# A change to a kernel

A Trainium2 kernel in Tile for eight cores. Each change is traced through the code before it is run; then its result is given, and at the end why.

## The inputs

From the reference program:

~~~python
kernel_name = 'mk_conv_preact_d2_conv_nhwc256_r2_291665'
_drawn_inputs = setup_float32
def setup_float32(seed: int=0):
    np.random.seed(seed)
    _w = jnp.asarray
    def _rec_inputs():
        import jax
        import jax.numpy as jnp
        _gk = jax.random.key(0)
        x = 7.22e-05 + 1 * jax.random.normal(jax.random.fold_in(_gk, 1), (32, 32, 32, 128), jnp.float32)
        return x
    x = _rec_inputs()
    def _L0_conv_setup():
        import jax, jax.numpy as jnp
        import numpy as np
        B, V, H, CIN, S = (32, 32, 32, 128, 128)
        key = jax.random.key(0)
        k1, k2 = jax.random.split(key)
        x = jax.random.normal(k1, (B, V, H, CIN), dtype=jnp.float32)
        accumulators = jax.random.uniform(k2, (V, H, CIN, S), dtype=jnp.float32, minval=0.1, maxval=1.1)
        return {'x': x, 'accumulators': accumulators}
    _L0_conv_all = _L0_conv_setup()
    _L0_conv_in = {k: v for k, v in _L0_conv_all.items() if k in ('accumulators',)}
    del _L0_conv_all
    def _L1_conv_setup():
        import jax, jax.numpy as jnp
        import numpy as np
        NEG_SLOPE = 0.01
        LN_EPS = 1e-05
        L2_EPS = 1e-12
        key = jax.random.key(0)
        ks = jax.random.split(key, 8)
        B, T, N, C = (16, 32, 32, 128)
        local_feat = jax.random.normal(ks[0], (B, T, N, C), dtype=jnp.float32)
        global_feat = jax.random.normal(ks[1], (B, C), dtype=jnp.float32)
        pos = jax.random.normal(ks[2], (B, T * N, 3), dtype=jnp.float32)
        adj_w = jax.random.normal(ks[3], (C, C), dtype=jnp.float32) * (1.0 / np.sqrt(C))
        affine_w = jax.random.normal(ks[4], (C, C), dtype=jnp.float32) * np.sqrt(2.0 / C)
        affine_b = jnp.zeros((C,), dtype=jnp.float32)
        ln_g = jnp.ones((C,), dtype=jnp.float32)
        ln_b = jnp.zeros((C,), dtype=jnp.float32)
        return {'local_feat': local_feat, 'global_feat': global_feat, 'pos': pos, 'adj_w': adj_w, 'affine_w': affine_w, 'affine_b': affine_b, 'ln_g': ln_g, 'ln_b': ln_b}
    _L1_conv_all = _L1_conv_setup()
    _L1_conv_in = {k: v for k, v in _L1_conv_all.items() if k in ('global_feat', 'pos', 'adj_w', 'affine_w', 'affine_b', 'ln_g', 'ln_b')}
    del _L1_conv_all
    return {'x': x, 'L0_conv_accumulators': _L0_conv_in['accumulators'], 'L1_conv_global_feat': _L1_conv_in['global_feat'], 'L1_conv_pos': _L1_conv_in['pos'], 'L1_conv_adj_w': _L1_conv_in['adj_w'], 'L1_conv_affine_w': _L1_conv_in['affine_w'], 'L1_conv_affine_b': _L1_conv_in['affine_b'], 'L1_conv_ln_g': _L1_conv_in['ln_g'], 'L1_conv_ln_b': _L1_conv_in['ln_b']}
def setup_float32(seed=0):
    import zlib
    import numpy as np
    out = dict(_drawn_inputs(seed))
    spreads = {'L1_conv_affine_b': (0.0, 0.1), 'L1_conv_ln_g': (1.0, 0.2), 'L1_conv_ln_b': (0.0, 0.1)}
    factors = {}
    for name, (base, spread) in spreads.items():
        noise = np.random.default_rng([zlib.crc32(name.encode()), seed]).standard_normal(out[name].shape)
        drawn = base * np.exp(spread * noise) if base else spread * noise
        out[name] = jnp.asarray(drawn.astype(out[name].dtype))
    for name, factor in factors.items():
        out[name] = (out[name] * factor).astype(out[name].dtype)
    return out
def setup_inputs():
    return {k: jnp.asarray(v).astype(jnp.bfloat16) for k, v in setup_float32(0).items()}
~~~

## The kernel

This version passes the check below. Lines that stand in the diff are not repeated here, as marked.

~~~python
import numpy as np
from concourse import mybir
import concourse.bass as bass
from concourse.libnrt import PhysicalAddress
from concourse.replica_groups import get_dma_mask_from_physical, logical_to_physical_core_id
BF = mybir.dt.bfloat16
F = mybir.dt.float32
ALU = mybir.AluOpType
ACT = mybir.ActivationFunctionType
AX = mybir.AxisListType
ENG = mybir.EngineType
G8 = [list(range(8))]
LN2 = 0.6931471805599453
def input_shard_spec():
    a = ("core_a", "core_b", "hbm")
    return {
        "x": (None, a, None, None),
        "L0_conv_accumulators": (a, None, None, None),
    }
def kernel(tc, ins, outs):
    nc = tc.nc
    x_d = ins["x"][:, :, :, :]
    acc_d = ins["L0_conv_accumulators"][:, :, :, :]
    out_d = outs[0][:, :, :, :].rearrange("b h w c -> (b h w) c")
    pid = nc.sync.partition_id()
    nc.scalar.preload_act_table_set("natural_log_exp_and_others")
    from contextlib import ExitStack
    es = ExitStack()
    with es:
# ... lines 30 to 40 stand in the diff
        vecs = const.tile([128, 3, 128], BF, name="vecs")
        nc.scalar.dma_start(out=W[:], in_=ins["L1_conv_adj_w"][:, :])
        nc.scalar.dma_start(out=Aw[:], in_=ins["L1_conv_affine_w"][:, :])
# ... lines 44 to 52 stand in the diff
                                pattern=[[-1, 128]], channel_multiplier=1)
        def block_ones(t, cols, step_p, step_c, width, val):
            nc.gpsimd.memset(t, val)
            nc.gpsimd.affine_select(out=t, in_=t, compare_op=ALU.is_ge, fill=0.0, base=0,
                                    pattern=[[-step_c, cols]], channel_multiplier=step_p)
            nc.gpsimd.affine_select(out=t, in_=t, compare_op=ALU.is_ge, fill=0.0, base=width - 1,
                                    pattern=[[step_c, cols]], channel_multiplier=-step_p)
        bsel = const.tile([128, 32], BF, name="bsel")
        block_ones(bsel[:], 32, 1, 4, 4, 2.0 ** -12)
        bselT = const.tile([32, 128], F, name="bselT")
        nc.gpsimd.memset(bselT[:], 1.0)
        nc.gpsimd.affine_select(out=bselT[:], in_=bselT[:], compare_op=ALU.is_ge, fill=0.0, base=0,
                                pattern=[[1, 128]], channel_multiplier=-4)
        nc.gpsimd.affine_select(out=bselT[:], in_=bselT[:], compare_op=ALU.is_ge, fill=0.0, base=3,
                                pattern=[[-1, 128]], channel_multiplier=4)
        gavg = const.tile([128, 32, 4], F, name="gavg")
        nc.gpsimd.memset(gavg[:], 0.25)
        nc.gpsimd.affine_select(out=gavg[:], in_=gavg[:], compare_op=ALU.is_ge, fill=0.0, base=0,
                                pattern=[[-4, 32], [0, 4]], channel_multiplier=1)
        nc.gpsimd.affine_select(out=gavg[:], in_=gavg[:], compare_op=ALU.is_ge, fill=0.0, base=3,
                                pattern=[[4, 32], [0, 4]], channel_multiplier=-1)
        ones = const.tile([128, 1], BF, name="ones")
        nc.gpsimd.memset(ones[:], 1.0)
        rnb = const.tile([128, 1], F, name="rnb")
        nc.gpsimd.memset(rnb[:], 20 * LN2)
# ... lines 78 to 86 stand in the diff
        rhs2 = const.tile([128, 256], BF, name="rhs2")
        bcB = const.tile([128, 2, 128], BF, name="bcB")
        hs = [main.tile([128, 8, 129], BF, name="hs%d" % i) for i in range(2)]
        for t in hs:
            nc.gpsimd.memset(t[:, :, 128:129], 1.0)
        ps0 = tc.psum_pool(name="ps0", bufs=1)
        with ps0 as ps:
            awt = ps.tile([128, 128], BF, name="awt")
            nc.tensor.transpose(awt[:], Aw[:], ident[:])
            am = const.tile([128, 1], F, name="am")
            nc.vector.tensor_reduce(am[:], awt[:], axis=AX.X, op=ALU.add)
            nc.vector.tensor_scalar(am[:], am[:], 1.0 / 128, None, op0=ALU.mult)
            nc.vector.tensor_scalar(rhs2[:, 0:128], awt[:], am[:], None, op0=ALU.subtract)
            nc.vector.tensor_copy(rhs2[:, 128:256], W[:])
            bm = const.tile([128, 1], F, name="bm")
            nc.vector.tensor_reduce(bm[:], vecs[:, 0, :], axis=AX.X, op=ALU.add)
            nc.vector.tensor_scalar(bm[:], bm[:], 1.0 / 128, None, op0=ALU.mult)
# ... lines 104 to 128 stand in the diff
            tmp = const.tile([32, 32], F, name="tmp")
            nc.vector.tensor_tensor(tmp[:], mv[:, 0:32], mv[:, 0:32], op=ALU.mult)
            nc.vector.tensor_tensor(tmp[:], mv[:, 32:64], tmp[:], op=ALU.subtract)
            nc.vector.tensor_scalar(tmp[:], tmp[:], 0.0, 1e-5, op0=ALU.max, op1=ALU.add)
            nc.scalar.activation(tmp[:], tmp[:], ACT.Ln)
            nc.scalar.activation(ss[:, 0:32], tmp[:], ACT.Exp, scale=-0.5)
            nc.vector.scalar_tensor_tensor(ss[:, 32:64], mv[:, 0:32], -1.0, ss[:, 0:32], op0=ALU.mult, op1=ALU.mult)
            sse = ps.tile([128, 64], F, name="sse")
            nc.tensor.matmul(sse[:], lhsT=bselT[:], rhs=ss[:], start=True, stop=True)
            ssc = const.tile([128, 2, 32], BF, name="ssc")
            nc.vector.tensor_copy(ssc[:], sse.rearrange("p (t g) -> p t g", t=2))
            ssx = const.tile([128, 2, 128], BF, name="ssx")
            nc.vector.tensor_copy(ssx.rearrange("p t (g i) -> p (t g) i", i=4),
                                  ssc.rearrange("p t (g i) -> p (t g) i", i=1).broadcast_to([128, 64, 4]))
            nc.vector.tensor_tensor(xm[:], xm[:], ssc[:, 0:1, :].broadcast_to([128, 32, 32]), op=ALU.mult)
            nc.vector.tensor_tensor(xm[:], xm[:], ssc[:, 1:2, :].broadcast_to([128, 32, 32]), op=ALU.add)
            mx = const.tile([128, 128], BF, name="mx")
            nc.gpsimd.memset(mx[:, 32:128], 0.0)
            nc.vector.tensor_reduce(mx[:, 0:32], xm[:], axis=AX.X, op=ALU.max)
            mtp = ps.tile([128, 128], BF, name="mtp")
            nc.tensor.transpose(mtp[:], mx[:], ident[:])
            mT = const.tile([128, 128], BF, name="mT")
            mTn = const.tile([128, 2, 128], BF, name="mTn")
            nc.vector.tensor_copy(mT[:], mtp[:])
# ... lines 153 to 241 stand in the diff
                nc.vector.tensor_scalar(rn[:, 0], nq[:], 1e-24, None, op0=ALU.max)
# ... lines 243 to 315 stand in the diff
~~~

## The check

Each version is built for the chip and then run in the instruction-level simulator with its race detector on. The run must end, and the outputs must be finite and agree with the reference within bounds. A version can fail by a data race, a semaphore race, a deadlock, NaN or inf, wrong values, a read of memory that it has not written, or a refusal by the build. The simulator fills memory that was never written with NaN and refuses most reads of bytes that still belong to an earlier tile. Tile gives a tile its slot at its first write; tiles of one tag take their slots in the order in which the code first writes them, while other ready work may be reordered; a deadlock over slots is found when the kernel is built.

## Change 1, to the kernel above

~~~diff
--- before.py
+++ after.py
@@ -30,11 +30,12 @@
         const = es.enter_context(tc.sbuf_pool(name="const", bufs=1))
         main = es.enter_context(tc.sbuf_pool(name="main", bufs=1))
         work = es.enter_context(tc.sbuf_pool(name="work", bufs=2))
+        epool = es.enter_context(tc.sbuf_pool(name="epool", bufs=4))
         xt = main.tile([128, 32, 128], BF, name="xt")
         xv = x_d.rearrange("b v h c -> (b v) h c")
         for k in range(4):
             nc.sync.dma_start(out=xt[:, 8 * k:8 * k + 8, :], in_=xv[:, 8 * k:8 * k + 8, :])
-        accv = acc_d.rearrange("v (q two) (k j) s -> two k v q (j s)", two=2, j=2)
+        accv = acc_d.rearrange("v (q two) (k j) s -> (two k) v q (j s)", two=2, j=2)
         acc = [main.tile([128, 4, 4, 256], BF, name="acc%d" % i) for i in range(4)]
         W = const.tile([128, 128], BF, name="W")
         Aw = const.tile([128, 128], BF, name="Aw")
@@ -44,9 +45,8 @@
         for i, n in enumerate(("L1_conv_affine_b", "L1_conv_ln_g", "L1_conv_ln_b")):
             nc.scalar.dma_start(out=vecs[:, i, :], in_=ins[n][:].partition_broadcast(128))
         for i in range(4):
-            for tw in range(2):
-                for v in range(4):
-                    nc.sync.dma_start(out=acc[i][64 * tw:64 * tw + 64, v], in_=accv[tw, :, v, 4 * i:4 * i + 4])
+            for v in range(4):
+                nc.sync.dma_start(out=acc[i][:, v], in_=accv[:, v, 4 * i:4 * i + 4])
         ident = const.tile([128, 128], BF, name="ident")
         nc.gpsimd.memset(ident[:], 0.0)
         nc.gpsimd.affine_select(out=ident[:], in_=ident[:], compare_op=ALU.not_equal, fill=1.0, base=0,
@@ -78,9 +78,7 @@
         sb_ = const.tile([128, 1], F, name="sb_")
         nc.gpsimd.memset(sb_[:], -12 * LN2)
         esel = const.tile([128, 32, 64], BF, name="esel")
-        nc.gpsimd.memset(esel[:], 0.0)
-        nc.gpsimd.affine_select(out=esel[:], in_=esel[:], compare_op=ALU.not_equal, fill=1.0, base=0,
-                                pattern=[[-1, 32], [0, 64]], channel_multiplier=1)
+        nc.gpsimd.tensor_copy(esel[:], ident[:, 0:32].rearrange("p (h o) -> p h o", o=1).broadcast_to([128, 32, 64]))
         e_t = [main.tile([128, 4, 4, 33], BF, name="e%d" % i) for i in range(3)]
         for t in e_t:
             nc.gpsimd.memset(t[:, :, :, 32:33], 1.0)
@@ -104,25 +102,32 @@
             for i in range(2):
                 nc.vector.tensor_scalar(bcB[:, i, :], vecs[:, 0, :], bm[:], None, op0=ALU.subtract)
             x2 = main.tile([128, 32, 128], BF, name="x2")
-            s1 = ps.tile([32, 512], F, name="s1")
-            s2 = ps.tile([32, 512], F, name="s2")
+            s1 = ps.tile([32, 2, 128], F, name="s1")
+            s2 = ps.tile([32, 2, 128], F, name="s2")
             xm = main.tile([128, 32, 32], BF, name="xm")
-            for k in range(8):
-                xk = xt[:, 4 * k:4 * k + 4, :]
-                nc.tensor.matmul(s1[:], lhsT=bsel[:], rhs=xk, start=(k == 0), stop=(k == 7))
-                nc.vector.tensor_tensor(x2[:, 4 * k:4 * k + 4, :], xk, xk, op=ALU.mult)
-                nc.tensor.matmul(s2[:], lhsT=bsel[:], rhs=x2[:, 4 * k:4 * k + 4, :], start=(k == 0), stop=(k == 7))
+            xm1 = main.tile([128, 32, 32, 2], BF, name="xm1")
+            for k in range(4):
+                xk = xt[:, 8 * k:8 * k + 8, :]
+                x2k = x2[:, 8 * k:8 * k + 8, :]
+                nc.vector.tensor_tensor(x2k, xk, xk, op=ALU.mult)
+                for h in range(8):
+                    f = dict(start=(k == 0 and h == 0), stop=(k == 3 and h == 7), skip_group_check=True)
+                    nc.tensor.matmul(s1[:, 0], lhsT=bsel[:], rhs=xt[:, 8 * k + h], **f)
+                for h in range(8):
+                    f = dict(start=(k == 0 and h == 0), stop=(k == 3 and h == 7), skip_group_check=True)
+                    nc.tensor.matmul(s2[:, 0], lhsT=bsel[:], rhs=x2[:, 8 * k + h], **f)
             st = const.tile([32, 64], F, name="st")
-            nc.vector.tensor_reduce(st[:, 0:32], s1.rearrange("b (h g i) -> b g h i", h=4, i=4), axis=AX.XY, op=ALU.add)
-            nc.vector.tensor_reduce(st[:, 32:64], s2.rearrange("b (h g i) -> b g h i", h=4, i=4), axis=AX.XY, op=ALU.add)
+            nc.vector.tensor_reduce(st[:, 0:32], s1[:, 0].rearrange("b (g i) -> b g i", i=4), axis=AX.X, op=ALU.add)
+            nc.vector.tensor_reduce(st[:, 32:64], s2[:, 0].rearrange("b (g i) -> b g i", i=4), axis=AX.X, op=ALU.add)
             sg = const.tile([32, 8, 64], F, name="sg")
             with tc.collective(replica_groups=G8, shared_outs=[sg[:]], sems=1) as cc:
                 inc = cc.remote_dma_broadcast_einops(sg[:], st[:], remote_sem=cc.sems[0], repeat="R p f -> S p R f")
                 cc.wait_inc(cc.sems[0], inc, acquire=[sg[:]])
-            for k in range(4):
-                nc.vector.tensor_reduce(xm[:, 8 * k:8 * k + 8, :],
-                                        xt[:, 8 * k:8 * k + 8, :].rearrange("p h (g i) -> p h g i", i=4),
-                                        axis=AX.X, op=ALU.max)
+            for k in range(2):
+                xk = xt[:, 16 * k:16 * k + 16, :].rearrange("p h (g i) -> p (h g) i", i=4)
+                xmk = xm1[:, 16 * k:16 * k + 16].rearrange("p h g i -> p (h g) i")
+                nc.vector.tensor_tensor(xmk, xk[:, :, 0:2], xk[:, :, 2:4], op=ALU.max)
+                nc.vector.tensor_tensor(xm[:, 16 * k:16 * k + 16].rearrange("p h g -> p (h g)"), xmk[:, :, 0], xmk[:, :, 1], op=ALU.max)
             mv = const.tile([32, 64], F, name="mv")
             nc.vector.tensor_reduce(mv[:], sg.rearrange("b r f -> b f r"), axis=AX.X, op=ALU.add)
             ss = const.tile([32, 64], F, name="ss")
@@ -153,89 +158,117 @@
             for j in range(2):
                 nc.vector.tensor_scalar(mTn[:, j, :], mtp[:], -1.0, None, op0=ALU.mult)
         xs = x2
-        Y = [main.tile([128, 8, 128], BF, name="Y%d" % i) for i in range(4)]
+        Y = main.tile([128, 4, 8, 128], BF, name="Y")
         x1 = [main.tile([128, 8, 128], BF, name="x1_%d" % i) for i in range(4)]
-        with tc.collective(replica_groups=G8, shared_outs=[t[:] for t in Y], sems=4) as cc, \
+        bst = main.tile([128, 4, 4, 6], F, name="bst")
+        def bn(b, ch):
+            nc.vector.bn_stats(bst[:, b, ch, :], Y[:, ch].rearrange("p r (b f) -> p r b f", b=4)[:, :, b, :])
+        with tc.collective(replica_groups=G8, shared_outs=[Y[:]], sems=4) as cc, \
                 tc.psum_pool(name="psL0", bufs=2, reuse_waits="tile") as ps:
+            def l0_exp(u):
+                ch, u2 = divmod(u, 2)
+                if u2 == 0:
+                    sl = slice(8 * ch, 8 * ch + 8)
+                    nc.vector.tensor_tensor(xs[:, sl, :], xt[:, sl, :], ssx[:, 0:1, :].broadcast_to([128, 8, 128]), op=ALU.mult)
+                    nc.vector.tensor_tensor(xs[:, sl, :], xs[:, sl, :], ssx[:, 1:2, :].broadcast_to([128, 8, 128]), op=ALU.add)
+                et = e_t[u % 3]
+                yp = ps.tile([128, 2, 2, 128], F, name="yp")
+                for q in range(2):
+                    h0 = 4 * u + 2 * q
+                    nc.tensor.matmul(yp[:, q], lhsT=esel[:, h0:h0 + 2, :].rearrange("p h k -> p (h k)"), rhs=mTn[:],
+                                     start=(q == 0), stop=False, skip_group_check=True)
+                    for j in range(2):
+                        nc.tensor.matmul(yp[:, q, j], lhsT=xs[:, h0:h0 + 2, :].rearrange("p h (k j) -> p j (h k)", j=2)[:, j],
+                                         rhs=ident[:], start=False, stop=True, skip_group_check=True)
+                nc.scalar.activation(et.rearrange("p a v b -> p a b v")[:, :, 0:32, :],
+                                     yp.rearrange("p q j (b v) -> p (q j) b v", v=4), ACT.Exp)
+            def l0_out(u):
+                ch, u2 = divmod(u, 2)
+                et = e_t[u % 3]
+                pt = ps.tile([128, 2, 512], F, name="pt")
+                for q in range(2):
+                    for v in range(4):
+                        sl0 = (4 * q + v) * 33
+                        for j in range(2):
+                            for ab in range(2):
+                                nc.tensor.matmul(pt[:, ab, sl0:sl0 + 33],
+                                                 lhsT=acc[ch][64 * ab:64 * ab + 64, v, 2 * u2 + q, 128 * j:128 * j + 128],
+                                                 rhs=et[64 * ab:64 * ab + 64, 2 * q + j, v, :],
+                                                 start=(j == 0), stop=(j == 1), skip_group_check=True)
+                R = ps.tile([128, 4, 128], F, name="R")
+                for hh in range(4):
+                    h = 4 * u + hh
+                    nc.tensor.matmul(R[:, hh], lhsT=xt[:, h, :], rhs=ident[:], start=(hh == 0), stop=False, skip_group_check=True)
+                    nc.tensor.matmul(R[:, hh], lhsT=esel[:, h, 0:1].broadcast_to([128, 128]), rhs=mT[:], start=False, stop=True, skip_group_check=True)
+                L = work.tile([128, 4, 4, 33], F, name="L")
+                nc.scalar.activation(L.rearrange("p (q a) v b -> p a q (v b)", a=2), pt[:, :, 0:264].rearrange("p a (q f) -> p a q f", q=2), ACT.Ln)
+                T = work.tile([128, 4, 4, 32], F, name="T")
+                nc.gpsimd.tensor_tensor(T.rearrange("p h v b -> p (h v) b"), L.rearrange("p h v b -> p (h v) b")[:, :, 0:32],
+                                        L.rearrange("p h v b -> p (h v) b")[:, :, 32:33].broadcast_to([128, 16, 32]), op=ALU.subtract)
+                xo = x1[ch].rearrange("p s (b v j) -> p j v (s b)", b=4, v=4)[:, 4 * u2:4 * u2 + 4]
+                nc.vector.tensor_tensor(xo, T[:], R.rearrange("p h (b v) -> p h v b", v=4), op=ALU.add)
+                if u2 == 1:
+                    inc = cc.remote_dma_broadcast_einops(Y[:, ch], x1[ch][:], remote_sem=cc.sems[ch], rearrange="R P S F -> S P R F")
+                    incs.append(inc)
             incs = []
+            with tc.manual_schedule(engines={ENG.PE}):
+                l0_exp(0)
+                for u in range(8):
+                    if u < 7:
+                        l0_exp(u + 1)
+                    l0_out(u)
             for ch in range(4):
-                sl = slice(8 * ch, 8 * ch + 8)
-                nc.vector.tensor_tensor(xs[:, sl, :], xt[:, sl, :], ssx[:, 0:1, :].broadcast_to([128, 8, 128]), op=ALU.mult)
-                nc.vector.tensor_tensor(xs[:, sl, :], xs[:, sl, :], ssx[:, 1:2, :].broadcast_to([128, 8, 128]), op=ALU.add)
-                for u2 in range(2):
-                    u = 2 * ch + u2
-                    et = e_t[u % 3]
-                    yp = ps.tile([128, 2, 2, 128], F, name="yp")
-                    for q in range(2):
-                        h0 = 4 * u + 2 * q
-                        nc.tensor.matmul(yp[:, q], lhsT=esel[:, h0:h0 + 2, :].rearrange("p h k -> p (h k)"), rhs=mTn[:], start=(q == 0), stop=False, skip_group_check=True)
-                        for j in range(2):
-                            nc.tensor.matmul(yp[:, q, j], lhsT=xs[:, h0:h0 + 2, :].rearrange("p h (k j) -> p j (h k)", j=2)[:, j], rhs=ident[:], start=False, stop=True, skip_group_check=True)
-                    nc.scalar.activation(et.rearrange("p a v b -> p a b v")[:, :, 0:32, :],
-                                         yp.rearrange("p q j (b v) -> p (q j) b v", v=4), ACT.Exp)
-                    pt = ps.tile([128, 2, 512], F, name="pt")
-                    for q in range(2):
-                        for v in range(4):
-                            for ab in range(2):
-                                sl0 = (4 * q + v) * 33
-                                for j in range(2):
-                                    nc.tensor.matmul(pt[:, ab, sl0:sl0 + 33],
-                                                     lhsT=acc[ch][64 * ab:64 * ab + 64, v, 2 * u2 + q, 128 * j:128 * j + 128],
-                                                     rhs=et[64 * ab:64 * ab + 64, 2 * q + j, v, :],
-                                                     start=(j == 0), stop=(j == 1), skip_group_check=True)
-                    L = work.tile([128, 2, 8, 33], F, name="L")
-                    nc.scalar.activation(L.rearrange("p a s b -> p a (s b)"), pt[:, :, 0:264], ACT.Ln)
-                    T = work.tile([128, 2, 2, 4, 32], F, name="T")
-                    for ab in range(2):
-                        Lv = L[:, ab].rearrange("p (q v) b -> p q v b", q=2)
-                        nc.gpsimd.tensor_tensor(T[:, :, ab], Lv[:, :, :, 0:32], Lv[:, :, :, 32:33].broadcast_to([128, 2, 4, 32]), op=ALU.subtract)
-                    R = ps.tile([128, 4, 128], F, name="R")
-                    for hh in range(4):
-                        h = 4 * u + hh
-                        nc.tensor.matmul(R[:, hh], lhsT=xt[:, h, :], rhs=ident[:], start=(hh == 0), stop=False, skip_group_check=True)
-                        nc.tensor.matmul(R[:, hh], lhsT=esel[:, h, 0:1].broadcast_to([128, 128]), rhs=mT[:], start=False, stop=True, skip_group_check=True)
-                    xo = x1[ch].rearrange("p s (b v j) -> p j v (s b)", b=4, v=4)[:, 4 * u2:4 * u2 + 4]
-                    nc.vector.tensor_tensor(xo, T.rearrange("p q a v b -> p (q a) v b"),
-                                            R.rearrange("p h (b v) -> p h v b", v=4), op=ALU.add)
-                incs.append(cc.remote_dma_broadcast_einops(Y[ch][:], x1[ch][:], remote_sem=cc.sems[ch], rearrange="R P S F -> S P R F"))
-            for ch in range(4):
-                cc.wait_inc(cc.sems[ch], incs[ch], acquire=[Y[ch][:]])
+                cc.wait_inc(cc.sems[ch], incs[ch], acquire=[Y[:, ch]])
+            for b in range(4):
+                for ch in range(4):
+                    bn(b, ch)
         gat = [main.tile([128, 8, 512], BF, name="gat%d" % i) for i in range(8)]
+        obs = [main.tile([128, 4, 128], BF, name="ob%d" % i) for i in range(8)]
+        gm = const.tile([128, 4, 4], F, name="gm")
+        m2 = const.tile([128, 4, 2], F, name="m2")
+        bag = const.tile([128, 4, 2], F, name="bag")
+        nmr = const.tile([128, 4], F, name="nmr")
         with tc.collective(replica_groups=G8, shared_outs=[t[:] for t in gat], sems=8) as cc, \
                 tc.psum_pool(name="psS", bufs=3, reuse_waits="tile") as psS, \
                 tc.psum_pool(name="psU", bufs=2, reuse_waits="tile") as psU, \
                 tc.psum_pool(name="psM", bufs=1, reuse_waits="tile") as psM:
-            def Yb(b):
-                return [Y[ch].rearrange("p r (b v j) -> p r b v j", b=4, v=4)[:, :, b] for ch in range(4)]
-            mvp = const.tile([128, 4, 2], F, name="mvp")
-            for b in range(4):
-                bst = work.tile([128, 4, 6], F, name="bst")
-                for ch in range(4):
-                    nc.vector.bn_stats(bst[:, ch, :], Y[ch].rearrange("p r (b f) -> p r b f", b=4)[:, :, b, :])
-                bag = work.tile([128, 2], F, name="bag")
-                nc.vector.bn_aggr(bag[:], bst[:])
-                m2 = work.tile([128, 2], F, name="m2")
-                nc.vector.tensor_copy(m2[:, 0:1], bag[:, 0:1])
-                nc.vector.scalar_tensor_tensor(m2[:, 1:2], bag[:, 0:1], bag[:, 0:1], bag[:, 1:2], op0=ALU.mult, op1=ALU.add)
-                gp = psM.tile([128, 2], F, name="misc")
-                nc.tensor.matmul(gp[:], lhsT=gavg.rearrange("p a b -> p (a b)"), rhs=m2[:], start=True, stop=True)
-                gm = work.tile([128, 4], F, name="gm")
-                nc.vector.tensor_copy(gm[:, 0:2], gp[:])
-                nc.vector.scalar_tensor_tensor(gm[:, 2:3], gm[:, 0:1], gm[:, 0:1], gm[:, 1:2], op0=ALU.mult, op1=ALU.subtract)
-                nc.vector.tensor_scalar(gm[:, 2:3], gm[:, 2:3], -1.0, 0.0, op0=ALU.mult, op1=ALU.max)
-                nc.vector.tensor_scalar(gm[:, 2:3], gm[:, 2:3], 1e-5, None, op0=ALU.add)
-                nc.scalar.activation(gm[:, 3:4], gm[:, 2:3], ACT.Ln)
-                nc.scalar.activation(gm[:, 3:4], gm[:, 3:4], ACT.Exp, scale=-0.5)
-                nmr = work.tile([128, 1], F, name="nmr")
-                nc.vector.scalar_tensor_tensor(nmr[:], gm[:, 0:1], -1.0, gm[:, 3:4], op0=ALU.mult, op1=ALU.mult)
+            def gn_finish(b0, b1):
+                n = b1 - b0
+                for b in range(b0, b1):
+                    nc.vector.bn_aggr(bag[:, b], bst[:, b])
+                nc.vector.tensor_copy(m2[:, b0:b1, 0], bag[:, b0:b1, 0])
+                nc.vector.tensor_tensor(m2[:, b0:b1, 1], bag[:, b0:b1, 0], bag[:, b0:b1, 0], op=ALU.mult)
+                nc.vector.tensor_tensor(m2[:, b0:b1, 1], m2[:, b0:b1, 1], bag[:, b0:b1, 1], op=ALU.add)
+                gp = psM.tile([128, n, 2], F, name="gp", tag="misc")
+                nc.tensor.matmul(gp.rearrange("p b t -> p (b t)"), lhsT=gavg.rearrange("p a b -> p (a b)"),
+                                 rhs=m2[:, b0:b1, :].rearrange("p b t -> p (b t)"), start=True, stop=True)
+                a = slice(b0, b1)
+                nc.vector.tensor_copy(gm[:, a, 0:2], gp[:])
+                nc.vector.tensor_tensor(gm[:, a, 2], gm[:, a, 0], gm[:, a, 0], op=ALU.mult)
+                nc.vector.tensor_tensor(gm[:, a, 2], gm[:, a, 1], gm[:, a, 2], op=ALU.subtract)
+                nc.vector.tensor_scalar(gm[:, a, 2], gm[:, a, 2], 0.0, 1e-5, op0=ALU.max, op1=ALU.add)
+                nc.scalar.activation(gm[:, a, 3], gm[:, a, 2], ACT.Ln)
+                nc.scalar.activation(gm[:, a, 3], gm[:, a, 3], ACT.Exp, scale=-0.5)
+                nc.vector.scalar_tensor_tensor(nmr[:, a], gm[:, a, 0], -1.0, gm[:, a, 3], op0=ALU.mult, op1=ALU.mult)
+            st_ = [dict() for _ in range(4)]
+            def pro_g(b):
                 g = work.tile([128, 4, 8, 32], BF, name="g")
-                for ch in range(4):
-                    nc.vector.tensor_scalar(g[:, ch], Y[ch].rearrange("p r (b f) -> p r b f", b=4)[:, :, b, :],
-                                            gm[:, 3:4], nmr[:], op0=ALU.mult, op1=ALU.add)
+                nc.vector.tensor_scalar(g[:], Y.rearrange("p a r (b f) -> p a r b f", b=4)[:, :, :, b, :],
+                                        gm[:, b, 3:4], nmr[:, b:b + 1], op0=ALU.mult, op1=ALU.add)
                 gf = g.rearrange("p a r f -> p (a r f)")
                 g2 = work.tile([128, 1024], BF, name="g2")
-                nc.gpsimd.tensor_tensor(g2[:], gf, gf, op=ALU.mult)
-                nq = psM.tile([128, 8], F, name="misc")
+                (nc.vector if b == 0 else nc.gpsimd).tensor_tensor(g2[:], gf, gf, op=ALU.mult)
+                q = work.tile([128, 8, 128], BF, name="q")
+                st_[b].update(gf=gf, g2=g2, q=q)
+            def pro_x(b):
+                xc = work.tile([128, 8, 128], BF, name="xc")
+                for ch in range(4):
+                    nc.gpsimd.tensor_copy(xc.rearrange("p j (r v ch) -> p ch r v j", ch=4, v=4)[:, ch],
+                                          Y[:, ch].rearrange("p r (b v j) -> p r b v j", b=4, v=4)[:, :, b])
+                st_[b].update(xc=xc)
+            def pro_n(b):
+                nq = psM.tile([128, 8], F, name="nq", tag="misc")
+                g2 = st_[b]["g2"]
                 for i in range(8):
                     nc.tensor.matmul(nq[:, i:i + 1], lhsT=g2[:, 128 * i:128 * i + 128], rhs=ones[:], start=True, stop=True, skip_group_check=True)
                 rn = work.tile([128, 2, 8], F, name="rn")
@@ -243,73 +276,125 @@
                 nc.scalar.activation(rn[:, 0], rn[:, 0], ACT.Ln, scale=2.0 ** 40)
                 nc.scalar.activation(rn[:, 0], rn[:, 0], ACT.Exp, scale=-0.5, bias=rnb[:])
                 nc.vector.tensor_scalar(rn[:, 1], rn[:, 0], 5.0, None, op0=ALU.mult)
-                hst = hs[b % 2]
-                q = work.tile([128, 8, 128], BF, name="q")
-                for i2 in range(4):
-                    hq = psM.tile([128, 2, 256], F, name="misc")
-                    for k in range(2):
-                        i = 2 * i2 + k
-                        nc.tensor.matmul(hq[:, k], lhsT=gf[:, 128 * i:128 * i + 128], rhs=rhs2[:], start=True, stop=True, skip_group_check=True)
-                    nc.vector.tensor_tensor(hst[:, 2 * i2:2 * i2 + 2, 0:128], hq[:, :, 0:128], bcB[:], op=ALU.add)
-                    nc.vector.tensor_tensor(q[:, 2 * i2:2 * i2 + 2, :], hq[:, :, 128:256],
-                                            rn[:, 0, 2 * i2:2 * i2 + 2].rearrange("p (i o) -> p i o", o=1).broadcast_to([128, 2, 128]), op=ALU.mult)
-                qT = psM.tile([128, 8, 128], BF, name="misc")
+                st_[b].update(rn=rn)
+            def pro_hq(b, i2):
+                hst, gf, q, rn = hs[b % 2], st_[b]["gf"], st_[b]["q"], st_[b]["rn"]
+                hq = psM.tile([128, 2, 256], F, name="hq", tag="misc")
+                for k in range(2):
+                    i = 2 * i2 + k
+                    nc.tensor.matmul(hq[:, k], lhsT=gf[:, 128 * i:128 * i + 128], rhs=rhs2[:], start=True, stop=True, skip_group_check=True)
+                nc.vector.tensor_tensor(q[:, 2 * i2:2 * i2 + 2, :], hq[:, :, 128:256],
+                                        rn[:, 0, 2 * i2:2 * i2 + 2].rearrange("p (i o) -> p i o", o=1).broadcast_to([128, 2, 128]), op=ALU.mult)
+                nc.vector.tensor_tensor(hst[:, 2 * i2:2 * i2 + 2, 0:128], hq[:, :, 0:128], bcB[:], op=ALU.add)
+            def pro_q(b):
+                q = st_[b]["q"]
+                qT = psM.tile([128, 8, 128], BF, name="qT", tag="misc")
                 for i in range(8):
                     nc.tensor.transpose(qT[:, i], q[:, i], ident[:])
                 qn = work.tile([128, 8, 128], BF, name="qn")
                 nc.vector.tensor_copy(qn.rearrange("d j (rv ch) -> d ch rv j", ch=4),
                                       qT.rearrange("d (ch a) (r4 f) -> d ch (a r4 f)", ch=4, r4=4).rearrange("d ch (rv j) -> d ch rv j", j=8))
-                qf = qn.rearrange("d j p -> d (j p)")
-                xc = work.tile([128, 8, 128], BF, name="xc")
-                for ch in range(4):
-                    nc.gpsimd.tensor_copy(xc.rearrange("p j (r v ch) -> p ch r v j", ch=4, v=4)[:, ch], Yb(b)[ch])
-                for hf in range(2):
-                    un = 2 * b + hf
-                    u = psU.tile([128, 2, 512], F, name="u")
-                    for i in range(8):
-                        S = psS.tile([128, 512], F, name="S")
-                        nc.tensor.matmul(S[:], lhsT=gf[:, 128 * i:128 * i + 128], rhs=qf[:, 512 * hf:512 * hf + 512], start=True, stop=True)
-                        E = work.tile([128, 512], BF, name="E", bufs=4) if False else work.tile([128, 512], BF, name="E")
-                        nc.scalar.activation(E[:], S[:], ACT.Exp, scale=rn[:, 1, i:i + 1])
-                        for jj in range(4):
-                            c0 = (jj % 2) * 129
-                            nc.tensor.matmul(u[:, jj // 2, c0:c0 + 129], lhsT=E[:, 128 * jj:128 * jj + 128], rhs=hst[:, i, :],
-                                             start=(i == 0 and jj % 2 == 0), stop=(i == 7), skip_group_check=True)
-                    ub = work.tile([128, 4, 129], BF, name="ub")
-                    nc.vector.tensor_copy(ub.rearrange("p (a c) f -> p a (c f)", a=2), u[:, :, 0:258])
-                    sq = work.tile([128, 4, 129], BF, name="sq")
-                    nc.gpsimd.tensor_tensor(sq[:], ub[:], ub[:], op=ALU.mult)
-                    sm = work.tile([128, 3, 4], F, name="sm")
-                    nc.vector.tensor_reduce(sm[:, 0], sq[:, :, 0:128], axis=AX.X, op=ALU.add)
-                    nc.vector.tensor_scalar(sm[:, 1], sq[:, :, 128], 128e-5, None, op0=ALU.mult)
-                    nc.vector.tensor_tensor(sm[:, 1], sm[:, 0], sm[:, 1], op=ALU.add)
-                    nc.scalar.activation(sm[:, 2], sm[:, 1], ACT.Ln, scale=2.0 ** -31)
-                    nc.scalar.activation(sm[:, 2], sm[:, 2], ACT.Exp, scale=-0.5, bias=sb_[:])
-                    t = work.tile([128, 4, 128], BF, name="t")
-                    nc.vector.tensor_tensor(t[:], ub[:, :, 0:128], sm[:, 2].rearrange("p (j o) -> p j o", o=1).broadcast_to([128, 4, 128]), op=ALU.mult)
-                    nc.gpsimd.tensor_tensor(t[:], t[:], vecs[:, 1:2, :].broadcast_to([128, 4, 128]), op=ALU.mult)
-                    nc.gpsimd.tensor_tensor(t[:], t[:], vecs[:, 2:3, :].broadcast_to([128, 4, 128]), op=ALU.add)
-                    t2 = work.tile([128, 4, 128], BF, name="t2")
-                    nc.vector.scalar_tensor_tensor(t2[:], t[:], 0.01, t[:], op0=ALU.mult, op1=ALU.max)
-                    ym = psM.tile([128, 4, 128], BF, name="misc")
-                    for jj in range(4):
-                        nc.tensor.transpose(ym[:, jj], xc[:, 4 * hf + jj], ident[:])
-                    ob = main.tile([128, 4, 128], BF, name="ob%d" % un)
-                    nc.vector.tensor_tensor(ob[:], t2[:], ym[:], op=ALU.add)
-                    obf = ob.rearrange("p j c -> p (j c)")
-                    for arm in tc.SwitchCoreId([ENG.Pool], n=128):
-                        r = arm.logical % 8
-                        root = arm.logical - r
-                        d = logical_to_physical_core_id(root, 0)
-                        if r == 0:
-                            if un == 0:
-                                cc.wait_entry_barrier(synchronizes=[t_[:] for t_ in gat])
-                            n_inc = sum(bin(get_dma_mask_from_physical(logical_to_physical_core_id(root + k, 0), d)).count("1") for k in range(1, 8))
-                            cc.wait_inc(cc.sems[un], n_inc, acquire=[gat[un][:]])
-                        else:
-                            dst = PhysicalAddress.from_phys(d)
-                            cc.remote_dma(gat[un][:, r, :], obf, remote_sem=cc.sems[un], pid=dst.pnc, routing_id=dst.rid,
-                                          dma_engine_mask=get_dma_mask_from_physical(arm.pa.phys, d))
-                    ov = out_d.rearrange("(r b p f) c -> p r b (f c)", r=8, b=4, f=8)[:, :, b, 512 * hf:512 * hf + 512]
-                    nc.sync.dma_start(out=ov[:, 0], in_=obf, cond=(pid == 0))
-                    nc.sync.dma_start(out=ov[:, 1:8], in_=gat[un][:, 1:8], cond=(pid == 0))
+                st_[b].update(qf=qn.rearrange("d j p -> d (j p)"))
+            us, Es = {}, {}
+            def core_s(k):
+                un, i = divmod(k, 8)
+                b, hf = divmod(un, 2)
+                S = psS.tile([128, 512], F, name="S")
+                nc.tensor.matmul(S[:], lhsT=st_[b]["gf"][:, 128 * i:128 * i + 128], rhs=st_[b]["qf"][:, 512 * hf:512 * hf + 512], start=True, stop=True)
+                E = epool.tile([128, 512], BF, name="E")
+                nc.scalar.activation(E[:], S[:], ACT.Exp, scale=st_[b]["rn"][:, 1, i:i + 1])
+                Es[k] = E
+            def core_av(k):
+                un, i = divmod(k, 8)
+                if i == 0:
+                    us[un] = psU.tile([128, 2, 512], F, name="u")
+                u, E = us[un], Es.pop(k)
+                for jj in range(4):
+                    c0 = (jj % 2) * 129
+                    nc.tensor.matmul(u[:, jj // 2, c0:c0 + 129], lhsT=E[:, 128 * jj:128 * jj + 128], rhs=hs[(un // 2) % 2][:, i, :],
+                                     start=(i == 0 and jj % 2 == 0), stop=(i == 7), skip_group_check=True)
+            ts_ = {}
+            def post_a(un):
+                u = us.pop(un)
+                u4 = u[:, :, 0:258].rearrange("p a (c f) -> p a c f", c=2)
+                sm = work.tile([128, 3, 4], F, name="sm")
+                nc.scalar.activation(sm[:, 0].rearrange("p (a c) -> p a c", a=2), u4[:, :, :, 128], ACT.Square, scale=1e-5 ** 0.5)
+                ust = work.tile([128, 4, 6], F, name="ust")
+                uag = work.tile([128, 4, 2], F, name="uag")
+                for jj in range(4):
+                    nc.vector.bn_stats(ust[:, jj], u4[:, jj // 2, jj % 2, 0:128])
+                for jj in range(4):
+                    nc.vector.bn_aggr(uag[:, jj], ust[:, jj])
+                nc.vector.tensor_tensor(sm[:, 1], uag[:, :, 1], sm[:, 0], op=ALU.add)
+                nc.scalar.activation(sm[:, 2], sm[:, 1], ACT.Ln, scale=2.0 ** -24)
+                nc.scalar.activation(sm[:, 2], sm[:, 2], ACT.Exp, scale=-0.5, bias=sb_[:])
+                t = work.tile([128, 4, 128], BF, name="t")
+                nc.vector.tensor_tensor(t.rearrange("p (a c) f -> p a c f", a=2), u4[:, :, :, 0:128],
+                                        sm[:, 2].rearrange("p (a c o) -> p a c o", a=2, o=1).broadcast_to([128, 2, 2, 128]), op=ALU.mult)
+                nc.gpsimd.tensor_tensor(t[:], t[:], vecs[:, 1:2, :].broadcast_to([128, 4, 128]), op=ALU.mult)
+                nc.gpsimd.tensor_tensor(t[:], t[:], vecs[:, 2:3, :].broadcast_to([128, 4, 128]), op=ALU.add)
+                t2 = work.tile([128, 4, 128], BF, name="t2")
+                nc.gpsimd.scalar_tensor_tensor(t2[:], t[:], 0.01, t[:], op0=ALU.mult, op1=ALU.max)
+                ts_[un] = t2
+            def post_b(un):
+                b, hf = divmod(un, 2)
+                t2 = ts_.pop(un)
+                ym = psM.tile([128, 4, 128], BF, name="ym", tag="misc")
+                for jj in range(4):
+                    nc.tensor.transpose(ym[:, jj], st_[b]["xc"][:, 4 * hf + jj], ident[:])
+                nc.vector.tensor_tensor(obs[un][:], t2[:], ym[:], op=ALU.add)
+            def send(un):
+                b, hf = divmod(un, 2)
+                obf = obs[un].rearrange("p j c -> p (j c)")
+                for arm in tc.SwitchCoreId([ENG.Pool], n=128):
+                    r = arm.logical % 8
+                    root = arm.logical - r
+                    d = logical_to_physical_core_id(root, 0)
+                    if r == 0:
+                        if un == 0:
+                            cc.wait_entry_barrier(synchronizes=[t_[:] for t_ in gat])
+                        n_inc = sum(bin(get_dma_mask_from_physical(logical_to_physical_core_id(root + k, 0), d)).count("1") for k in range(1, 8))
+                        cc.wait_inc(cc.sems[un], n_inc, acquire=[gat[un][:]])
+                    else:
+                        dst = PhysicalAddress.from_phys(d)
+                        cc.remote_dma(gat[un][:, r, :], obf, remote_sem=cc.sems[un], pid=dst.pnc, routing_id=dst.rid,
+                                      dma_engine_mask=get_dma_mask_from_physical(arm.pa.phys, d))
+                ov = out_d.rearrange("(r b p f) c -> p r b (f c)", r=8, b=4, f=8)[:, :, b, 512 * hf:512 * hf + 512]
+                nc.sync.dma_start(out=ov[:, 0], in_=obf, cond=(pid == 0))
+                nc.sync.dma_start(out=ov[:, 1:8], in_=gat[un][:, 1:8], cond=(pid == 0))
+            inj = {}
+            def at(k, f, *a):
+                inj.setdefault(k, []).append((f, a))
+            for b in range(1, 4):
+                o = 16 * (b - 1)
+                at(o + 2, pro_g, b)
+                at(o + 3, pro_x, b)
+                at(o + 5, pro_n, b)
+                for i2 in range(4):
+                    at(o + 7 + i2, pro_hq, b, i2)
+                at(o + 11, pro_q, b)
+            for un in range(8):
+                o = 8 * (un + 1)
+                at(o, post_a, un)
+                at(o + 4, post_b, un)
+                at(o + 6, send, un)
+            with tc.manual_schedule(engines={ENG.PE}):
+                gn_finish(0, 1)
+                pro_g(0)
+                pro_n(0)
+                for i2 in range(4):
+                    pro_hq(0, i2)
+                pro_q(0)
+                pro_x(0)
+                core_s(0)
+                core_s(1)
+                gn_finish(1, 4)
+                for k in range(64):
+                    if k + 2 < 64:
+                        core_s(k + 2)
+                    for f, a in inj.pop(k, ()):
+                        f(*a)
+                    core_av(k)
+                for k in sorted(inj):
+                    for f, a in inj[k]:
+                        f(*a)
~~~

### Trace

1. Hunks in order.
 - Pool `epool` (bufs=4) is added; `accv` merges `(two k)`, so there is one DMA per `(i, v)` into `acc[i][:, v]`.
 - `esel` becomes a Pool copy of `ident[:, 0:32]`.
 - `s1`/`s2` become `[32, 2, 128]`, with 32 matmuls each into index 0. `xm` is built by two pairwise max passes through the new `xm1`.
 - `Y` becomes one tile, with `bst` and the `bn` calls in the first collective.
 - L0 is split into `l0_exp`/`l0_out` under `manual_schedule` on PE; `L` and `T` are re-laid.
 - `gm`, `m2`, `bag`, `nmr` become const tiles, and `obs` is a list in `main`.
 - The second stage becomes a pipeline over k = 0..63 with injected `pro_*`, `post_*` and `send`. The statistics use `bn_stats` on `u`.

2. `accv`: h = 2q + two, so `two` steps 128·128 = 16384 elements and `k` steps 2·128 = 256. Can `(two k)` be one stride? 64·256 = 16384, so yes. Partition 64·tw + k receives what the old pair of DMAs gave it. `acc[i][:, v]` is [128, 4, 256] on both sides.

3. `esel[p, h, :] = ident[p, h]`, which is 1 where p = h, as before. `ident` is filled by the memset and select above it, under the same name. The Trainium skill's GPSIMD page warns that consecutive Pool instructions are no barrier between cores, but each core here reads its own partitions, and Tile tracks the dependency.

4. `s1`: the first matmul (k=0, h=0) has start and the last (k=3, h=7) has stop. All 32 write `s1[:, 0]`, 128 columns in one bank; `s2` has its own bank. The sum over h now happens in PSUM and the reduce covers `i`, giving [32, 32] as before. `s1[:, 1]` is never written; is it read? Both reduces take `[:, 0]` only.

5. `xm`: h·32+g steps 4 elements, so `(h g)` merges. `max(x0,x2)` and `max(x1,x3)` go to `xm1`, and their maximum to `xm`. Two trips of 16 rows cover all 32, and `xm1` is fully written before it is read.

6. L0 PSUM: `yp` 1 bank ×2, `pt` 2 banks ×2, `R` 1 bank ×2, total 8. `pt` order is q, v, j, ab. Does the new interleave break accumulation, since start clears a whole bank's bits? Bank `ab` sees j=0 (start) then j=1 (add) for a slice; the matmul between goes to the other bank. Row tile 0 writes only bank 0 and row tile 64 only bank 1, so two row tiles never share a bank. Closed by `pt[:, ab, sl0:sl0 + 33]`.

7. `e_t`: at u=0, `l0_exp(1)` precedes `l0_out(0)`. At u=3, `l0_exp(4)` writes `e_t[1]`, last read by `l0_out(1)`. At u=7 no exp is issued. PE order never needs a slot freed by a later PE instruction: `yp(u+1)` needs Exp(u-1), `pt(u)` needs Ln(u-2), `R(u)` needs the add of u-2.

8. `L` index (q a), v, b: the input is `p a q f` with f = 132 = 4·33, the output `p a q (v b)`, so L[2q+a, v] matches h = 4u+2q+a. `T` subtracts column 32 over 16 (h v) rows. `xo`, `T` and the `R` view are all [128, 4, 4, 32], with one PSUM input on DVE.

9. `Y[:, ch]` is [128, 8, 128], the old `Y[ch]` shape. Four semaphores, four broadcasts at u = 1, 3, 5, 7, four waits acquiring disjoint slices. All slices are acquired before the emitted `bn` reads and `pro_g`'s whole read.

10. `gn_finish(0, 1)` then `(1, 4)`: m2 = [mean, mean²+var]; after group averaging, variance = E2 − mean². This equals the old double negation. The matmul rhs is 2 or 6 contiguous fp32 columns. `gm[:, b]` and `nmr[:, b]` are written before `pro_g(b)`: b=0 after the first call, b=1 at k=2.

11. Second-stage PSUM: S 3 + u 4 + misc 1 = 8 banks. E: `core_s(k+2)` runs before `core_av(k)`, so at most 3 are live, against 4 slots. Last trips: k=61 issues S(63), 62 and 63 issue none. `u(2)` at k=16 needs `u(0)`, whose readers are in `post_a(0)` at k=8.

12. Prologue timing: b=1 has g at 2, xc at 3, nq at 5, hq at 7..10, qT at 11; `core_s(16)` is issued at k=14. For b=3 qT is at 43 and `core_s(48)` at 46. `hs[0]` for b=2 is rewritten at 23..26, after `core_av(15)`. g(2) at k=18 follows the last `core_s` of b=0 (issued at k=13); rn(2) and qn(2) come later still.

13. Can `xc` deadlock over two slots? `pro_x(2)` is at k=19, while xc(0) is last read by `post_b(1)` at k=20, later in the code. The copy is on Pool; the read is PE transposes. Those need xc(0) and the misc slot. The previous misc tile is ym(0) from k=12, freed by the DVE add needing `t2(0)`, whose Pool work stands at k=8, before xc(2). No PE instruction before k=20 needs xc(2). PE therefore gets there and frees xc(0). The same holds for xc(3) at 35 against ym(3) at 36, with ym(2) needing Pool work of k=24. No cycle.

14. Other misc readers: hq needs rn from the earlier nq; nq(2) at 21 needs g2 from k=18, ahead of xc in Pool order, and ym(1) drained through t2(1) from k=16. None needs later PE work.

15. `send`: sends run at k = 14, 22, ..., 70, un=0 first, so the entry barrier stays in the first. Root waits on its own semaphore per un; the other cores need no more of the root's Pool after its ready signal for this collective. No cross-core cycle. `obs[un]` is written at `post_b`, two steps before.

16. `post_a`: variance + 1e-5·d² by `Square` with scale √1e-5 on column 128, which is the ones column of `hs`. Old: (128V)·2^-31 = V·2^-24; new: V·2^-24, same bias. The weights and bias are centred, so variance equals the old mean square. `t` has one PSUM input. PSUM is read only by ACT and DVE; Pool reads `t` and `vecs` in SBUF.

17. Legality: `bn_aggr` now takes [128, 6], one record, instead of [128, 4, 6]; and `scalar_tensor_tensor` moves to Pool with SBUF operands. The Trainium skill does not say that either is barred; both stay open as build risks.

18. Space: main 153088, const 12514, work 2·16688 = 33376, epool 4096: 203074 bytes. The Trainium skill's SBUF page gives about 208 KiB usable, leaving about 9,700 less padding.

19. Forecast: no ordering, slot or value fault was found. The riskiest new access is xc(2) written into xc(0)'s slot; it closes on `at(o + 4, post_b, un)`, whose transposes depend on nothing behind that copy. What remains is builder acceptance of the forms in step 17 and of slice-wise acquire on `Y`.

Verdict before the run: it passes the check (chance of passing: 77 in 100).

### Result

The version was refused by the build.

~~~text
ValueError: I-1043: Engine Pool is invalid for TensorScalarPtr instruction. Must be DVE. A scalar_tensor_tensor runs only on the Vector engine (DVE), and the compiler refuses the program. Use nc.vector.scalar_tensor_tensor
~~~

## Trying a fix

Step 17 listed this as a build risk: I-1043 refuses engine Pool for TensorScalarPtr, the `scalar_tensor_tensor` that writes `t2` in `post_a`. It must be issued on DVE through `nc.vector`. The other printed calls of that form already use it; Pool keeps its `tensor_tensor` work.

~~~diff
--- before.py
+++ after.py
@@ -335,5 +335,5 @@
                 nc.gpsimd.tensor_tensor(t[:], t[:], vecs[:, 2:3, :].broadcast_to([128, 4, 128]), op=ALU.add)
                 t2 = work.tile([128, 4, 128], BF, name="t2")
-                nc.gpsimd.scalar_tensor_tensor(t2[:], t[:], 0.01, t[:], op0=ALU.mult, op1=ALU.max)
+                nc.vector.scalar_tensor_tensor(t2[:], t[:], 0.01, t[:], op0=ALU.mult, op1=ALU.max)
                 ts_[un] = t2
             def post_b(un):
~~~

The refused instruction runs on DVE with the same operands, both in SBUF, as the earlier version did, and no tile or byte is added. The DVE write of `t2` waits for the Pool additions into `t`, which need no later DVE result, so no new cycle arises. What may still be hidden is a later refusal, such as of the one-record `bn_aggr`, or a slot deadlock around `xc`. Chance of passing: 80 in 100.

The patched version passed the check.

The run confirms that the engine of this one call was the fault: the build accepts the program and the check passes, though the patched version was not run on a chip. The patch cures the fault for the check. Its only new ordering between Pool and DVE is the one that the data demand: DVE waits for Pool's additions into `t`, where before it waited for Pool's `t2`. It gives up one part of the change, the leaky-ReLU step on Pool, and no other printed line needs mending. The feared `xc` deadlock and `bn_aggr` refusal did not appear.

## Why change 1 failed

The deciding rule pairs engine with instruction: a `scalar_tensor_tensor` runs only on the Vector engine. It comes from the build's message. Shapes, dtypes, SBUF placement and the literal 0.01 do not enter. Before the change the same operation, with the same operands, was protected by being issued as `nc.vector.scalar_tensor_tensor`.

On a chip. The build refuses this version, so no program exists and nothing reaches a chip.

The trace in hindsight. Step 17 named the right line but left it open, and step 19 still forecast a pass. SBUF operands are not enough to make an elementwise form legal on Pool, although this kernel's `nc.gpsimd.tensor_tensor` calls with such operands are accepted.

The printed code gave a warning, not proof: the diff removes the `nc.vector` form of this very line, and every other printed `scalar_tensor_tensor` is on `nc.vector`, while the other printed `nc.gpsimd` calls are `memset`, `affine_select`, `tensor_copy` and `tensor_tensor`.

The other doubt of step 17, `bn_aggr` on one [128, 6] record, and the slice-wise acquire on `Y` in step 19 stand unchanged in the patched version, so the build accepts both. Step 17 is wrong, however, that the [128, 6] form comes instead of [128, 4, 6]: `gn_finish` still passes `bst[:, b]`, which is [128, 4, 6], and the one-record form `ust[:, jj]` is an added use in `post_a`. Step 1 also puts the `bn` calls in the first collective; they stand in the collective of `Y`, which comes after that of `sg`.

Step 15 says that the root waits on its semaphore. `cc.wait_inc` holds no engine here: it declares the count, and the root's later accesses to `gat[un]` wait for it.

To carry over. When a change moves an instruction from `nc.vector` to `nc.gpsimd`, check that this exact instruction exists on Pool; `scalar_tensor_tensor` does not, although `tensor_tensor` does.
